# A change to a kernel

A Trainium2 kernel in Tile. Each change is traced through the code before it is run; then its result is given, and at the end why.

## The inputs

From the reference program:

~~~python
kernel_name = 'mk_adaln_d2_jaxref_r8_933be4'
~~~

The reference program's inputs, by name, type and shape:

~~~text
L0_attn_x: float32 [4, 1024, 128]
L0_attn_Wq: float32 [128, 128]
L0_attn_bq: float32 [128]
L0_attn_Wk: float32 [128, 128]
L0_attn_bk: float32 [128]
L0_attn_Wv: float32 [128, 128]
L0_attn_bv: float32 [128]
L0_attn_Wo: float32 [128, 128]
L0_attn_bo: float32 [128]
L0_ffn_gate_w: float32 [16, 128]
L0_ffn_gate_bias: float32 [16]
L0_ffn_w1: float32 [16, 64, 128]
L0_ffn_w2: float32 [16, 128, 64]
L0_ffn_w3: float32 [16, 64, 128]
L0_ffn_ws1: float32 [64, 128]
L0_ffn_ws2: float32 [128, 64]
L0_ffn_ws3: float32 [64, 128]
L0_c: float32 [4, 128]
L0_wmod: float32 [128, 768]
L1_attn_w_qkv: float32 [384, 128]
L1_attn_w_out: float32 [128, 128]
L1_ffn_wqkv: float32 [2, 128, 1536]
L1_ffn_q_scale: float32 [2, 64]
L1_ffn_k_scale: float32 [2, 64]
L1_ffn_wo: float32 [2, 512, 128]
L1_ffn_ln_g: float32 [2, 128]
L1_ffn_ln_b: float32 [2, 128]
L1_ffn_w1: float32 [2, 128, 682]
L1_ffn_b1: float32 [2, 682]
L1_ffn_w2: float32 [2, 341, 128]
L1_ffn_b2: float32 [2, 128]
L1_c: float32 [4, 128]
L1_wmod: float32 [128, 768]
~~~

## The kernel

This version passes the check below. Parts that the changes do not touch are left out, as marked.

~~~python
from contextlib import ExitStack
import numpy as np
import concourse.bass as bass
import concourse.tile as tile
from concourse import mybir
from concourse._compat import with_exitstack
from concourse.masks import make_identity
F32 = mybir.dt.float32
BF16 = mybir.dt.bfloat16
AF = mybir.ActivationFunctionType
ALU = mybir.AluOpType
AX = mybir.AxisListType
PSUM = bass.MemoryType.PSUM
P = 128
B, N, D = 4, 1024, 128
NT = N // P
BLK = 512
NB = N // BLK
NEG = -1.0e30
H0 = 16
E, INTER, TOPK, NG, TOPG = 16, 64, 4, 4, 2
PREFIX = 16
HEADS, DH, DEPTH = 8, 64, 2
HID = 341
CH = (128, 128, 85)
V_BO, V_LG, V_LB, V_B1, V_B2, V_END = 0, 1, 3, 5, 17, 19
C1_END = 1360
R_BQ, R_BV, R_GB, R_QK, R_END = 0, 128, 256, 272, 272 + 2 * 2 * DH
def staggered(units):
    live = []
    for u in units:
        live.append(u)
        live = [x for x in live if next(x, u) is None]
    while live:
        live = [x for x in live if next(x, live) is None]
@with_exitstack
def adaln_blocks(ctx: ExitStack, tc: tile.TileContext, a: dict, out: bass.AP):
    nc = tc.nc
    pe, act, dve, pool = nc.tensor, nc.scalar, nc.vector, nc.gpsimd
    cp = ctx.enter_context(tc.tile_pool(name="const", bufs=1))
    res = ctx.enter_context(tc.tile_pool(name="res", bufs=1))
    def const(name, shape, dtype=F32):
        return cp.tile(shape, dtype, tag=name, name=name)
    def const0(name, shape):
        return c0.tile(shape, F32, tag=name, name=name)
    def bc(ap, shape):
        return ap.unsqueeze(len(ap.shape)).to_broadcast(shape)
    hp = ctx.enter_context(tc.tile_pool(name="hT", bufs=1))
    ctx0 = ctx.enter_context(ExitStack())
    c0 = ctx0.enter_context(tc.tile_pool(name="const0", bufs=1))
    xp = ctx0.enter_context(tc.tile_pool(name="xin", bufs=2))
    xin = []
    def load_x(b):
        t = xp.tile([P, NT, D], F32, tag="xin", name=f"xin{b}")
        nc.sync.dma_start(out=t, in_=a["x"][b * N : (b + 1) * N, :].rearrange("(t p) d -> p t d", p=P))
        xin.append(t)
# ... lines 57 to 71 left out
    hm16, hm4 = hm[:, 0:H0], hm[:, H0 : H0 + 4]
# ... lines 73 to 75 left out
    identb = const("identb", [P, P], BF16)
# ... lines 77 to 83 left out
    xT = [res.tile([P, N], F32, tag=f"xT{b}", name=f"xT{b}") for b in range(B)]
    mods = []
    with tc.tile_pool(name="modps", bufs=2, space=PSUM) as mp:
        sc = const("sc", [P, 2, B])
        act.activation(sc, cT, AF.Silu)
        for blk in range(2):
            ps = mp.tile([P, 6, B], F32, tag="mod", name=f"modps{blk}")
# ... lines 91 to 96 left out
            for j in (2, 5):
                sgn = cp.tile([P, B], F32, tag=f"sgn{blk}{j}", name=f"sgn{blk}{j}")
                dve.tensor_scalar(sgn, m[:, j, :], 0.0, 2.0, ALU.is_ge, ALU.mult)
                mag = cp.tile([P, B], F32, tag=f"mag{blk}{j}", name=f"mag{blk}{j}")
# ... lines 101 to 105 left out
    def layernorm(pp, wp, src, dst, scale, bias, name):
        mean = pp.tile([P, BLK], F32, tag="ln", name=f"mean_{name}")
        pe.matmul(mean, lhsT=avg, rhs=src, start=True, stop=True)
        xc = wp.tile([P, BLK], F32, tag="xc", name=f"xc_{name}")
        dve.tensor_tensor(xc, src, mean, ALU.subtract)
        sq = wp.tile([P, BLK], F32, tag="sq", name=f"sq_{name}")
        act.activation(sq, xc, AF.Square)
        yield
        var = pp.tile([P, BLK], F32, tag="ln", name=f"var_{name}")
        for i in range(4):
            pe.matmul(var[:, i : i + 1], lhsT=sq[:, i * P : (i + 1) * P], rhs=avg[:, 0:1], start=True, stop=True)
        sd = wp.tile([P, 4], F32, tag="sd", name=f"sd_{name}")
        act.activation(sd, var[:, 0:4], AF.Sqrt, bias=eps)
        dve.reciprocal(sd, sd)
        dg = wp.tile([P, 4, P], F32, tag="dg", name=f"dg_{name}")
# ... lines 121 to 123 left out
        rstd = pp.tile([P, BLK], F32, tag="ln", name=f"rstd_{name}")
# ... lines 125 to 127 left out
    def ln_all(src, jscale, jbias, m, pp, wp, name, before=None):
        hs = [hp.tile([P, N], F32, tag=f"hT{b}", name=f"{name}{b}") for b in range(B)]
        def units():
            for b in range(B):
                for k in range(NB):
                    s = slice(k * BLK, (k + 1) * BLK)
                    if before is not None:
                        before(b, k)
                    yield layernorm(
                        pp, wp, src[b][:, s], hs[b][:, s], m[:, jscale, b : b + 1], m[:, jbias, b : b + 1], f"{name}_{b}_{k}"
                    )
        staggered(units())
        return hs
    m = mods[0]
    with tc.tile_pool(name="p0", bufs=4, space=PSUM) as pp, tc.tile_pool(name="w0", bufs=3) as wp:
        def to_features(b, k):
            if k == 0 and b + 2 < B:
                load_x(b + 2)
            tp = pp.tile([P, BLK], F32, tag="tr", name=f"xtr_{b}_{k}")
            for i in range(4):
                pe.transpose(tp[:, i * P : (i + 1) * P], xin[b][:, 4 * k + i, :], ident)
            dve.tensor_copy(xT[b][:, k * BLK : (k + 1) * BLK], tp)
        hT = ln_all(xT, 1, 0, m, pp, wp, "h0", to_features)
# ... lines 151 to 164 left out
    wqkv1 = const("wqkv1", [P, 3, D])
    nc.scalar.dma_start(out=wqkv1, in_=a["wqkv1"])
    wout1 = const("wout1", [P, D])
# ... lines 168 to 183 left out
    with tc.tile_pool(name="mkp", bufs=1) as wp:
        mk32 = wp.tile([P, 2 * P], F32, tag="mk32", name="mk32")
        nc.sync.dma_start(out=mk32, in_=a["masks"])
        dve.tensor_copy(mk.rearrange("p i k -> p (i k)"), mk32)
        c32 = wp.tile([P, C1_END], F32, tag="c32", name="c32")
        nc.sync.dma_start(out=c32, in_=a["cb1"])
        dve.tensor_copy(cb1, c32)
    mks = cb1[:, 0:224].rearrange("p (v k) -> p v k", v=2)
    rk, eh, mt = cb1[:, 224:352], cb1[:, 352:480], cb1[:, 480:576]
    mt0 = cb1[:, 576:960].rearrange("p (c k) -> p c k", c=4)
    eg = cb1[:, 960:1216].rearrange("p (g k) -> p g k", g=2)
    rg, mg = cb1[:, 1216:1344], cb1[:, 1344:1360]
    s_attn = float((8.0**0.5) ** -0.25)
    with (
        tc.tile_pool(name="p1a", bufs=2, space=PSUM) as pqv,
        tc.tile_pool(name="p1b", bufs=2, space=PSUM) as pmid,
        tc.tile_pool(name="p1c", bufs=2, space=PSUM) as pctx,
        tc.tile_pool(name="w1a", bufs=3) as wp,
    ):
        gabo = const("gabo", [P, B])
        dve.tensor_scalar(gabo, m[:, 2, :], cols[:, V_BO : V_BO + 1], None, ALU.mult)
        def linear(b, k, qT, cps):
            nm = f"{b}_{k}"
            ps = pqv.tile([P, 4, 2, D], F32, tag="qv", name=f"qv_{nm}")
# ... lines 208 to 210 left out
            q = wp.tile([P, 4, D], F32, tag="q", name=f"q_{nm}")
            dve.tensor_tensor(q, ps[:, :, 0, :], rows[:, R_BQ : R_BQ + D].unsqueeze(1).to_broadcast([P, 4, D]), ALU.add)
            v = wp.tile([P, 4, D + 1], F32, tag="v", name=f"v_{nm}")
# ... lines 214 to 216 left out
            red = wp.tile([P, 4 * H0], F32, tag="red", name=f"red_{nm}")
# ... lines 218 to 221 left out
            sm = wp.tile([P, 4 * H0], F32, tag="sm", name=f"sm_{nm}")
# ... lines 223 to 225 left out
            ek = wp.tile([P, 4, D], F32, tag="ek", name=f"ek_{nm}")
            act.activation(ek, q, AF.Exp)
            yield
            tp = pmid.tile([P, BLK], F32, tag="mid", name=f"qtr_{nm}")
# ... lines 230 to 236 left out
            rs = wp.tile([P, 1], F32, tag="rs", name=f"rs_{b}")
            dve.reciprocal(rs, cps[:, D : D + 1])
            cx = wp.tile([P, H0, 8], F32, tag="cx", name=f"cx_{b}")
# ... lines 240 to 242 left out
            tp = pmid.tile([P, BLK], F32, tag="mid", name=f"cxtr_{b}")
            pe.transpose(tp[:, 0:P], cx.rearrange("p h e -> p (h e)"), ident)
            cxT = wp.tile([P, D], F32, tag="cxT", name=f"cxT_{b}")
            act.copy(cxT, tp[:, 0:P])
            yield
            mps = pmid.tile([P, BLK], F32, tag="mid", name=f"mps_{b}")
            pe.matmul(mps[:, 0:D], lhsT=cxT, rhs=wo0, start=True, stop=True)
            mo = wp.tile([P, D], F32, tag="mo", name=f"mo_{b}")
            act.copy(mo, mps[:, 0:D])
            yield
            for n in range(NB):
                s = slice(n * BLK, (n + 1) * BLK)
                ops = pmid.tile([P, BLK], F32, tag="mid", name=f"o0_{b}_{n}")
                pe.matmul(ops, lhsT=mo, rhs=qT[:, s], start=True, stop=True)
                og = wp.tile([P, BLK], F32, tag="og", name=f"og_{b}_{n}")
                act.activation(og, ops, AF.Identity, bias=gabo[:, b : b + 1], scale=m[:, 2, b : b + 1])
                pool.tensor_tensor(xT[b][:, s], xT[b][:, s], og, ALU.add)
        def linear_units():
            for b in range(B):
                qT = wp.tile([P, N], F32, tag="qT", name=f"qT0_{b}")
                cps = pctx.tile([P, D + 1], F32, tag="ctx", name=f"ctx_{b}")
                for k in range(NB):
                    yield linear(b, k, qT, cps)
        staggered(linear_units())
    with tc.tile_pool(name="p2", bufs=4, space=PSUM) as pp, tc.tile_pool(name="w2a", bufs=3) as wp:
        hT = ln_all(xT, 4, 3, m, pp, wp, "h1")
    with (
        tc.tile_pool(name="p3", bufs=1, space=PSUM) as pgate,
        tc.tile_pool(name="p4", bufs=2, space=PSUM) as pp,
        tc.tile_pool(name="p4y", bufs=1, space=PSUM) as py,
        tc.tile_pool(name="w3", bufs=2) as wr,
        tc.tile_pool(name="w4", bufs=3) as wp,
    ):
        triE = tri[:, 0 : E * E].unsqueeze(1).to_broadcast([P, NT, E * E])
        triG = tri[:, E * E :].unsqueeze(1).to_broadcast([P, NT, NG * NG])
        def rank(vals, n, tri_b, nm):
            own, other = vals.unsqueeze(3).to_broadcast([P, NT, n, n]), vals.unsqueeze(2).to_broadcast([P, NT, n, n])
            eq = wr.tile([P, NT, n, n], F32, tag=f"eq{n}", name=f"eq{n}_{nm}")
            gt = wr.tile([P, NT, n, n], F32, tag=f"gt{n}", name=f"gt{n}_{nm}")
# ... lines 282 to 287 left out
            r = wr.tile([P, NT, n], F32, tag=f"rank{n}", name=f"rank{n}_{nm}")
# ... lines 289 to 291 left out
        def route(b):
            lg = pgate.tile([P, NT, E], F32, tag="gate", name=f"gate_{b}")
            for t in range(NT):
                pe.matmul(lg[:, t, :], lhsT=hT[b][:, t * P : (t + 1) * P], rhs=wgate, start=True, stop=True)
            so = wr.tile([P, NT, E], F32, tag="so", name=f"so_{b}")
            act.activation(so, lg, AF.Sigmoid)
            sb = wr.tile([P, NT, E], F32, tag="sb", name=f"sb_{b}")
            dve.tensor_tensor(sb, so, rows[:, R_GB : R_GB + E].unsqueeze(1).to_broadcast([P, NT, E]), ALU.add)
            gm = wr.tile([P, NT, NG], F32, tag="gm", name=f"gm_{b}")
# ... lines 301 to 303 left out
            pen = wr.tile([P, NT, NG], F32, tag="pen", name=f"pen_{b}")
# ... lines 305 to 310 left out
            cb = wr.tile([P, NT, E], F32, tag="comb", name=f"comb{b}")
            dve.scalar_tensor_tensor(cb, re, float(TOPK), so, ALU.is_lt, ALU.mult)
            combs[b] = cb
        def experts(b, k, c, y):
# ... lines 315 to 320 left out
            h1 = pp.tile([P, BLK], F32, tag="h1", name=f"h1_{nm}")
            pe.matmul(h1[:r], lhsT=wa, rhs=hT[b][:, s], start=True, stop=True)
            h3 = pp.tile([P, BLK], F32, tag="h3", name=f"h3_{nm}")
            pe.matmul(h3[:r], lhsT=wb, rhs=hT[b][:, s], start=True, stop=True)
            u = wp.tile([P, BLK], F32, tag="u", name=f"u_{nm}")
            act.activation(u[:r], h1[:r], AF.Silu)
            g = wp.tile([P, BLK], F32, tag="g", name=f"g_{nm}")
            dve.tensor_tensor(g[:r], u[:r], h3[:r], ALU.mult)
            if not shared:
                ce = wp.tile([P, 4, 2, INTER], F32, tag="ce", name=f"ce_{nm}")
                w = combs[b][:, 4 * k : 4 * k + 4, 2 * c : 2 * c + 2]
                pool.tensor_copy(ce, bc(w, [P, 4, 2, INTER]))
                cw = pp.tile([P, BLK], F32, tag="cw", name=f"cw_{nm}")
# ... lines 334 to 340 left out
        def expert_units():
            route(0)
            for b in range(B):
                for k in range(NB):
                    if k == NB - 1 and b + 1 < B:
                        route(b + 1)
                    y = py.tile([P, BLK], F32, tag="y", name=f"y_{b}_{k}")
                    for c in range(E // 2 + 1):
                        yield experts(b, k, c, y)
# ... lines 350 to 352 left out
    with tc.tile_pool(name="p5", bufs=4, space=PSUM) as pp, tc.tile_pool(name="w5", bufs=3) as wp:
        hT = ln_all(xT, 1, 0, m, pp, wp, "h2")
    scale1 = float(1.0 / np.sqrt(np.float32(8.0)))
    KB = 32
    W3 = 3 * KB
    NC = N // KB
    with (
        tc.tile_pool(name="p6s", bufs=4, space=PSUM) as pS,
        tc.tile_pool(name="p6t", bufs=2, space=PSUM) as pT,
        tc.tile_pool(name="p6o", bufs=1, space=PSUM) as pO,
        tc.tile_pool(name="p6m", bufs=1, space=PSUM) as pM,
        tc.tile_pool(name="w6b", bufs=2) as wb,
        tc.tile_pool(name="w6", bufs=3) as wp,
    ):
        hm32, hm64 = hx[:, 0:32], hx[:, 32:96]
        def attend1(b):
            q1 = wb.tile([P, N], F32, tag="q", name=f"q1_{b}")
            kt = wb.tile([P, N], F32, tag="k", name=f"k1_{b}", bufs=1)
            kx = wb.tile([P, NC, 4, KB], F32, tag="kx", name=f"kx_{b}")
            kg = wb.tile([P, H0, PREFIX], F32, tag="kg", name=f"kg_{b}")
            nmt = wb.tile([P, N + 2 * KB], BF16, tag="nmt", name=f"nmt_{b}")
            pool.memset(nmt[:, N:], 0.0)
            for k in range(NB):
                s = slice(k * BLK, (k + 1) * BLK)
                qp = pM.tile([P, BLK], F32, tag="mid", name=f"qp_{b}_{k}")
                pe.matmul(qp, lhsT=wqkv1[:, 0, :], rhs=hT[b][:, s], start=True, stop=True)
                act.activation(q1[:, s], qp, AF.Copy, scale=scale1)
                kp = pM.tile([P, BLK], F32, tag="mid", name=f"kp_{b}_{k}")
                pe.matmul(kp, lhsT=wqkv1[:, 1, :], rhs=hT[b][:, s], start=True, stop=True)
                dve.tensor_copy(kt[:, s], kp)
                for i in range(4):
                    c0 = 16 * k + 4 * i
                    pool.tensor_tensor(
                        kx[:, c0 : c0 + 4],
                        kt[:, c0 * KB : (c0 + 4) * KB].rearrange("p (c k) -> p c k", k=KB).unsqueeze(2).to_broadcast([P, 4, 4, KB]),
                        hm4.unsqueeze(1).unsqueeze(3).to_broadcast([P, 4, 4, KB]),
                        ALU.mult,
                    )
                if k == 0:
                    pool.tensor_tensor(
                        kg, kt[:, 0:PREFIX].unsqueeze(1).to_broadcast([P, H0, PREFIX]), bc(hm16, [P, H0, PREFIX]), ALU.mult
                    )
            vp = pM.tile([P, D], F32, tag="mid", name=f"vgp_{b}")
            hr = wb.tile([P, 8, PREFIX], F32, tag="hrg", name=f"hrg_{b}")
            pool.tensor_copy(hr, hT[b][:, 0:PREFIX].unsqueeze(1).to_broadcast([P, 8, PREFIX]))
            pe.matmul(vp, lhsT=hr.rearrange("p h k -> p (h k)"), rhs=wqkv1[:, 2, :], start=True, stop=True)
            vg = wb.tile([P, 2, 64], F32, tag="vg", name=f"vg_{b}")
            dve.tensor_tensor(vg, vp.rearrange("p (g c) -> p g c", g=2), hm64.unsqueeze(1).to_broadcast([P, 2, 64]), ALU.mult)
            vbs, pts, pgs = {}, {}, {}
            HB = 256
            def values(t):
                hr = wp.tile([P, 4, 4, KB], F32, tag="hr", name=f"hr_{b}_{t}")
                pool.tensor_copy(hr, hT[b][:, t * P : (t + 1) * P].rearrange("p (c k) -> p c k", k=KB).unsqueeze(2).to_broadcast([P, 4, 4, KB]))
                vp = pM.tile([P, 4, D], F32, tag="mid", name=f"vp_{b}_{t}")
                for c in range(4):
                    pe.matmul(vp[:, c, :], lhsT=hr[:, c].rearrange("p h k -> p (h k)"), rhs=wqkv1[:, 2, :], start=True, stop=True)
                v = wp.tile([P, 16, 32], F32, tag="vb", name=f"vb_{b}_{t}", bufs=5)
                dve.tensor_tensor(v, vp.rearrange("p c (j e) -> p (c j) e", e=32), hm32.unsqueeze(1).to_broadcast([P, 16, 32]), ALU.mult)
                vbs[t] = v
            def maxima(t):
                nt = f"{b}_{t}"
                S = [pS.tile([P, 4, W3 + PREFIX], F32, tag="s", name=f"s_{nt}_{j}") for j in range(4)]
                for j in range(4):
                    pe.matmul(S[j], lhsT=identb, rhs=mks[:, min(t, 1), :].unsqueeze(1).to_broadcast([P, 4, W3 + PREFIX]), start=True, stop=False)
                for a in range(4):
                    i = 4 * t + a
                    lo = max(0, 2 - i)
                    for j in range(4):
                        rw = slice(32 * j, 32 * j + 32)
                        o = S[j][32 * a : 32 * a + 32, :, lo * KB : W3].rearrange("p h (c k) -> p h c k", k=KB)
                        pe.matmul(
                            o,
                            lhsT=q1[rw, i * KB : (i + 1) * KB],
                            rhs=kx[rw, i - 2 + lo : i + 1].rearrange("p c h k -> p h c k"),
                            start=False,
                            stop=False,
                        )
                for j in range(4):
                    rw = slice(32 * j, 32 * j + 32)
                    pe.matmul(S[j][:, :, W3:], lhsT=q1[rw, t * P : (t + 1) * P], rhs=kg[rw, 4 * j : 4 * j + 4, :], start=False, stop=True)
                mx = wp.tile([P, H0], F32, tag="mx", name=f"mx_{nt}")
                for j in range(4):
                    dve.tensor_reduce(mx[:, 4 * j : 4 * j + 4], S[j], AX.X, ALU.max, negate=True)
                nm = wp.tile([P, 4, 2, H0], BF16, tag="nm", name=f"nm_{nt}")
                mxb = mx.unsqueeze(1).to_broadcast([P, 4, H0])
                dve.tensor_copy(nm[:, :, 0, :], mxb)
                dve.tensor_tensor(nm[:, :, 1, :], mxb, nm[:, :, 0, :], ALU.subtract)
                tp = pM.tile([P, P], BF16, tag="mid", name=f"nmtr_{nt}")
                pe.transpose(tp, nm.rearrange("p r l h -> p (r l h)"), identb)
                act.copy(nmt[:, t * P : (t + 1) * P], tp)
            def weights(t):
                nt = f"{b}_{t}"
                for jp in (0, 2):
                    T = {}
                    for j in (jp, jp + 1):
                        rw = slice(32 * j, 32 * j + 32)
                        T[j] = pT.tile([P, 4, W3], F32, tag="t", name=f"t_{nt}_{j}")
                        if t == 0:
                            m0 = mt0[rw]
                        else:
                            m0 = mt[rw].unsqueeze(1).to_broadcast([32, 4, W3])
                        pe.matmul(T[j], lhsT=rk[rw], rhs=m0, start=True, stop=False)
                    for j in (jp, jp + 1):
                        rw = slice(32 * j, 32 * j + 32)
                        win = nmt[rw, t * P : t * P + W3]
                        win = bass.AP(tensor=win.tensor, offset=win.offset, ap=[win.ap[0], [KB, 4], [1, W3]])
                        pe.matmul(T[j], lhsT=eh[rw], rhs=win, start=False, stop=False)
                    for c in range(4):
                        q0 = (4 * t + c) * KB
                        w = min(W3, N - q0)
                        for j in (jp, jp + 1):
                            rw = slice(32 * j, 32 * j + 32)
                            pe.matmul(T[j][:, c, 0:w], lhsT=kx[rw, 4 * t + c].rearrange("p h k -> p (h k)"), rhs=q1[rw, q0 : q0 + w], start=False, stop=(c == 3))
                    for j in (jp, jp + 1):
                        pt = wp.tile([P, 4, W3], F32, tag="pt", name=f"pt_{nt}_{j}", bufs=20)
                        act.activation(pt, T[j], AF.Exp)
                        pts[t, j] = pt
            def prefix(m):
                s = slice(m * HB, (m + 1) * HB)
                G = pT.tile([P, 2, HB], F32, tag="t", name=f"g_{b}_{m}")
                for g in range(2):
                    pe.matmul(G[:, g, :], lhsT=kg[:, 8 * g : 8 * g + 8, :].rearrange("p h k -> p (h k)"), rhs=q1[:, s], start=True, stop=False)
                    pe.matmul(G[:, g, :], lhsT=eg[0:32, g, :], rhs=nmt[0:32, s], start=False, stop=(m > 0))
                    if m == 0:
                        pe.matmul(G[:, g, 0:PREFIX], lhsT=rg[0:PREFIX], rhs=mg[0:PREFIX], start=False, stop=True)
                pg = wp.tile([P, 2, HB], F32, tag="pg", name=f"pg_{b}_{m}", bufs=2)
                act.activation(pg, G, AF.Exp)
                pgs[m] = pg
            def outputs(m, os):
                O = pO.tile([P, 2, HB], F32, tag="o", name=f"o_{b}_{m}")
                at = (m % 2) * HB
                for x in range(2):
                    for g in range(2):
                        pe.matmul(O[64 * g : 64 * g + 64, x, :], lhsT=hm64 if x else vg[:, g, :], rhs=pgs[m][:, g, :], start=(x == 0), stop=False, skip_group_check=True)
                cs = [c for c in range(8 * m - 2, 8 * m + 8) if c >= 0]
                for c in cs:
                    lo, hi = max(c * KB, m * HB), min(c * KB + W3, (m + 1) * HB)
                    for x in range(2):
                        for j in range(4):
                            pe.matmul(
                                O[32 * j : 32 * j + 32, x, lo - m * HB : hi - m * HB],
                                lhsT=hm32 if x else vbs[c // 4][:, 4 * (c % 4) + j, :],
                                rhs=pts[c // 4, j][:, c % 4, lo - c * KB : hi - c * KB],
                                start=False,
                                stop=(c == cs[-1]),
                                skip_group_check=True,
                            )
                rs = wp.tile([P, HB], F32, tag="rs", name=f"rs_{b}_{m}", bufs=2)
                dve.reciprocal(rs, O[:, 1, :])
                dve.tensor_tensor(os[:, at : at + HB], O[:, 0, :], rs, ALU.mult)
            maxima(0)
            os = None
            for t in range(NT):
                if t + 1 < NT:
                    maxima(t + 1)
                values(t)
                weights(t)
                if t % 2 == 0:
                    continue
                m = t // 2
                if m % 2 == 0:
                    os = wb.tile([P, BLK], F32, tag="os", name=f"os_{b}_{t}")
                prefix(m)
                outputs(m, os)
                if m % 2 == 0:
                    continue
                k = m // 2
                s = slice(k * BLK, (k + 1) * BLK)
                yp = pM.tile([P, BLK], F32, tag="mid", name=f"y1_{b}_{k}")
                pe.matmul(yp, lhsT=wout1, rhs=os, start=True, stop=True)
                dve.scalar_tensor_tensor(xT[b][:, s], yp, mods[1][:, 2, b : b + 1], xT[b][:, s], ALU.mult, ALU.add)
        for b in range(B):
            attend1(b)
    with tc.tile_pool(name="p7", bufs=4, space=PSUM) as pp, tc.tile_pool(name="w7", bufs=3) as wp:
        yT = ln_all(xT, 4, 3, m, pp, wp, "h3")
    def shifted(wp, b, nm):
        h = wp.tile([P, N], F32, tag="hs", name=f"hs_{nm}")
        pool.memset(h[64:128, 0:1], 0.0)
        dve.tensor_copy(h[0:64, :], yT[b][0:64, :])
        dve.tensor_copy(h[64:128, 1:N], yT[b][64:128, 0 : N - 1])
        return h
    for l in range(DEPTH):
        wqkv, wo, w1l, w2l = wl[l]
        with (
            tc.tile_pool(name=f"p8s{l}", bufs=3, space=PSUM) as pscore,
            tc.tile_pool(name=f"p8m{l}", bufs=5, space=PSUM) as pmid,
            tc.tile_pool(name=f"w8t{l}", bufs=1) as wt,
            tc.tile_pool(name=f"w8r{l}", bufs=6) as ring,
            tc.tile_pool(name=f"w8{l}", bufs=2) as wp,
        ):
            ab = wt.tile([P, 2, NT, 2, DH], F32, tag="ab", name=f"ab_{l}")
# ... lines 544 to 555 left out
            def project(b, t, w, hs):
                nt = f"{l}_{b}_{t}_{w}"
                ps = pmid.tile([P, BLK], F32, tag="mid", name=f"qk_{nt}")
                pe.matmul(ps, lhsT=hs[:, t * P : (t + 1) * P], rhs=wqkv[:, w, :], start=True, stop=True)
                ph = ps.rearrange("p (h e) -> p h e", e=DH)
                sq = wp.tile([P, HEADS, DH], F32, tag="sq", name=f"sq_{nt}")
                act.activation(sq, ph, AF.Square)
                rn = wp.tile([P, HEADS], F32, tag="rn", name=f"rn_{nt}", bufs=4)
# ... lines 564 to 567 left out
                qn = wp.tile([P, HEADS, DH], F32, tag="qn", name=f"qn_{nt}", bufs=4)
                dve.tensor_tensor(qn, ph, bc(rn, [P, HEADS, DH]), ALU.mult)
                rb = wp.tile([P, HEADS, DH], F32, tag="rb", name=f"rb_{nt}", bufs=3)
# ... lines 571 to 579 left out
                tp = pmid.tile([P, BLK], F32, tag="mid", name=f"qktr_{nt}")
                for i in range(4):
                    pe.transpose(tp[:, i * P : (i + 1) * P], qf[:, i * P : (i + 1) * P], ident)
                o = ring.tile([P, 4, P], F32, tag=f"qk{w}", name=f"qkT_{nt}")
                act.copy(o.rearrange("p i q -> p (i q)"), tp)
                kept[b, t, w] = o
            def values(b, t, hs):
                nt = f"{l}_{b}_{t}"
                ps = pmid.tile([P, BLK], F32, tag="mid", name=f"v_{nt}")
                pe.matmul(ps, lhsT=hs[:, t * P : (t + 1) * P], rhs=wqkv[:, 2, :], start=True, stop=True)
                v = ring.tile([P, HEADS, DH + 1], F32, tag="v", name=f"vs_{nt}")
                pool.memset(v[:, :, DH : DH + 1], 1.0)
                act.copy(v[:, :, 0:DH], ps.rearrange("p (h e) -> p h e", e=DH))
                ve = ring.tile([P, HEADS, DH + 1], F32, tag="ve", name=f"ve_{nt}")
                pool.tensor_copy(ve[0:64], v[0:64])
                if t == 0:
                    pool.memset(ve[64:128], 0.0)
                else:
                    pool.tensor_copy(ve[64:128], kept[b, t - 1, "v"][64:128])
                kept[b, t, "v"], kept[b, t, "ve"] = v, ve
                yield
            def attend(b, t, j):
# ... lines 602 to 604 left out
                S = pscore.tile([P, 4, P], F32, tag="s", name=f"s_{nt}")
# ... lines 606 to 614 left out
                nmx = wp.tile([P, 4], F32, tag="nmx", name=f"nmx_{nt}", bufs=4)
                dve.tensor_reduce(nmx, S, AX.X, ALU.max)
                dve.tensor_scalar(nmx, nmx, -8.0, None, ALU.mult)
                pr = wp.tile([P, 4, P], F32, tag="pr", name=f"pr_{nt}", bufs=3)
# ... lines 619 to 622 left out
                tp = pmid.tile([P, BLK], F32, tag="mid", name=f"ptr_{nt}")
                for h in range(4):
                    pe.transpose(tp[:, h * P : (h + 1) * P], pr[:, h, :], ident)
                pt = wp.tile([P, 4, P], F32, tag="pt", name=f"pt_{nt}", bufs=3)
# ... lines 627 to 629 left out
                o = pmid.tile([P, BLK], F32, tag="mid", name=f"o_{nt}")
# ... lines 631 to 635 left out
                rs = wp.tile([P, 4, 1], F32, tag="rs", name=f"rs_{nt}", bufs=4)
                dve.reciprocal(rs, o[:, :, DH : DH + 1])
                if j == 0:
                    kept[b, t, "o"] = wp.tile([P, 4, 2, DH], F32, tag="on", name=f"on_{nt}", bufs=3)
# ... lines 640 to 644 left out
                tp = pmid.tile([P, BLK], F32, tag="mid", name=f"otr_{nt}")
# ... lines 646 to 648 left out
                if i == 0:
                    kept[b, "os"] = wp.tile([P, 4, BLK], F32, tag="os", name=f"os_{nt}")
# ... lines 651 to 656 left out
                yp = pmid.tile([P, BLK], F32, tag="mid", name=f"yp_{nt}")
# ... lines 658 to 676 left out
        with (
            tc.tile_pool(name=f"p9l{l}", bufs=2, space=PSUM) as pp,
            tc.tile_pool(name=f"p9{l}", bufs=2, space=PSUM) as pag,
            tc.tile_pool(name=f"w9h{l}", bufs=1) as whn,
            tc.tile_pool(name=f"w9{l}", bufs=3) as wp,
        ):
            hn = [whn.tile([P, N], F32, tag=f"hn{b}", name=f"hn{l}_{b}") for b in range(B)]
            def norm_units():
                for b in range(B):
                    hs = shifted(wp, b, f"m{l}_{b}")
                    for k in range(NB):
                        s = slice(k * BLK, (k + 1) * BLK)
                        lg, lb = cols[:, V_LG + l : V_LG + l + 1], cols[:, V_LB + l : V_LB + l + 1]
                        yield layernorm(pp, wp, hs[:, s], hn[b][:, s], lg, lb, f"m{l}_{b}_{k}")
            def mlp(b, k, j, r, y):
                s = slice(k * BLK, (k + 1) * BLK)
                nm = f"{l}_{b}_{k}_{j}"
                ap = pag.tile([P, BLK], F32, tag="a", name=f"a_{nm}")
                pe.matmul(ap[:r], lhsT=w1l[:, j * P : j * P + r], rhs=hn[b][:, s], start=True, stop=True)
                gp = pag.tile([P, BLK], F32, tag="g", name=f"gm_{nm}")
                pe.matmul(gp[:r], lhsT=w1l[:, HID + j * P : HID + j * P + r], rhs=hn[b][:, s], start=True, stop=True)
                ba, bg = V_B1 + 6 * l + j, V_B1 + 6 * l + 3 + j
                g = wp.tile([P, BLK], F32, tag="ge", name=f"ge_{nm}")
                act.activation(g[:r], gp[:r], AF.Gelu, bias=cols[:r, bg : bg + 1])
                u = wp.tile([P, BLK], F32, tag="um", name=f"um_{nm}")
# ... lines 702 to 706 left out
            def mlp_units():
                for b in range(B):
                    for k in range(NB):
                        y = pag.tile([P, BLK], F32, tag="y", name=f"ym{l}_{b}_{k}")
                        for j, r in enumerate(CH):
                            yield mlp(b, k, j, r, y)
            staggered(norm_units())
            staggered(mlp_units())
    with tc.tile_pool(name="p10", bufs=4, space=PSUM) as pp, tc.tile_pool(name="w10", bufs=3) as wp:
        for b in range(B):
            for k in range(NB):
                s = slice(k * BLK, (k + 1) * BLK)
                dve.scalar_tensor_tensor(xT[b][:, s], yT[b][:, s], m[:, 5, b : b + 1], xT[b][:, s], ALU.mult, ALU.add)
                tp = pp.tile([P, BLK], F32, tag="tr", name=f"otr_{b}_{k}")
                for i in range(4):
                    pe.transpose(tp[:, i * P : (i + 1) * P], xT[b][:, k * BLK + i * P : k * BLK + (i + 1) * P], ident)
                o = wp.tile([P, 4, D], F32, tag="o", name=f"out_{b}_{k}")
# ... lines 724 to 726 left out
def _masks():
    p = np.arange(P)[:, None]
    s = np.arange(P)[None, :]
    even = np.where(s < 64, s, s - 128)
    key = np.where(p < 64, even, s)
    out = []
    for first in (True, False):
        ok = (p >= key) & (p - key <= 64)
        if first:
            ok &= key >= 0
        out.append(np.where(ok, 0.0, NEG))
    return np.concatenate(out, 1).astype(np.float32)
# ... lines 739 to 764 left out
def _own_head():
    p = np.arange(P)[:, None]
    return np.concatenate([p // n == np.arange(w)[None, :] // 8 for n, w in ((32, 32), (16, 64))], 1).astype(np.float32)
def _head_masks():
    p = np.arange(P)[:, None]
    parts = [p // 8 == np.arange(H0)[None, :], (p // 8) % 4 == np.arange(4)[None, :]]
    return np.concatenate(parts, 1).astype(np.float32)
def _tri():
    parts = [(np.arange(n)[None, :] < np.arange(n)[:, None]).reshape(-1) for n in (E, NG)]
    return np.concatenate(parts)[None, :].astype(np.float32)
# ... lines 775 to 783 left out
    scale = base[None, :] ** power[:, None]
    scale = np.concatenate([scale, scale], -1)
# ... lines 786 to 838 left out
def kernel(**inputs):
# ... lines 840 to 843 left out
    aps = {
        k: nc.dram_tensor(f"in_{k}", list(v.shape), mybir.dt.from_np(v.dtype), kind="ExternalInput").ap() for k, v in arrays.items()
    }
    out = nc.dram_tensor("out_0", [B * N, D], F32, kind="ExternalOutput").ap()
# ... lines 848 to 852 left out
~~~

## The check

Each version is built for the chip and then run in the instruction-level simulator with its race detector on. The run must end, and the outputs must be finite and agree with the reference within bounds. A version can fail by a data race, a semaphore race, a deadlock, NaN or inf, wrong values, a read of memory that it has not written, or a refusal by the build. The simulator fills memory that was never written with NaN and refuses most reads of bytes that still belong to an earlier tile. Tile gives a tile its slot at its first write; tiles of one tag take their slots in the order in which the code first writes them, while other ready work may be reordered; a deadlock over slots is found when the kernel is built. The race detector takes semaphore waits and drains, with what follows from them, as order. Queue order serves between TensorE's matmuls and transposes, except in the row-tile case below; on another engine it does not order a compute instruction's write after an earlier compute instruction's read, whatever the distance. It also counts as data races, when nothing orders them, two engines on one PSUM bank and 32-partition quadrant, reads included; two matmuls from different row tiles of one tiling mode into one bank and quadrant; and two Pool instructions in which different Q7 cores both read or both write the same 16 partitions, the cores being counted from each operand's start partition. A wait on an engine's compute instruction covers its earlier compute instructions. Most reads of SBUF or PSUM bytes last written under another tensor's name are refused, padding included.

## Change 1, to the kernel above

~~~diff
--- before.py
+++ after.py
@@ -356,6 +356,7 @@
     KB = 32
     W3 = 3 * KB
     NC = N // KB
+    NG8 = B * NT
     with (
         tc.tile_pool(name="p6s", bufs=4, space=PSUM) as pS,
         tc.tile_pool(name="p6t", bufs=2, space=PSUM) as pT,
@@ -363,166 +364,189 @@
         tc.tile_pool(name="p6m", bufs=1, space=PSUM) as pM,
         tc.tile_pool(name="w6b", bufs=2) as wb,
         tc.tile_pool(name="w6", bufs=3) as wp,
+        tc.manual_schedule(engines={mybir.EngineType.PE}),
     ):
         hm32, hm64 = hx[:, 0:32], hx[:, 32:96]
-        def attend1(b):
-            q1 = wb.tile([P, N], F32, tag="q", name=f"q1_{b}")
-            kt = wb.tile([P, N], F32, tag="k", name=f"k1_{b}", bufs=1)
-            kx = wb.tile([P, NC, 4, KB], F32, tag="kx", name=f"kx_{b}")
-            kg = wb.tile([P, H0, PREFIX], F32, tag="kg", name=f"kg_{b}")
-            nmt = wb.tile([P, N + 2 * KB], BF16, tag="nmt", name=f"nmt_{b}")
-            pool.memset(nmt[:, N:], 0.0)
-            for k in range(NB):
-                s = slice(k * BLK, (k + 1) * BLK)
-                qp = pM.tile([P, BLK], F32, tag="mid", name=f"qp_{b}_{k}")
-                pe.matmul(qp, lhsT=wqkv1[:, 0, :], rhs=hT[b][:, s], start=True, stop=True)
-                act.activation(q1[:, s], qp, AF.Copy, scale=scale1)
-                kp = pM.tile([P, BLK], F32, tag="mid", name=f"kp_{b}_{k}")
-                pe.matmul(kp, lhsT=wqkv1[:, 1, :], rhs=hT[b][:, s], start=True, stop=True)
-                dve.tensor_copy(kt[:, s], kp)
-                for i in range(4):
-                    c0 = 16 * k + 4 * i
-                    pool.tensor_tensor(
-                        kx[:, c0 : c0 + 4],
-                        kt[:, c0 * KB : (c0 + 4) * KB].rearrange("p (c k) -> p c k", k=KB).unsqueeze(2).to_broadcast([P, 4, 4, KB]),
-                        hm4.unsqueeze(1).unsqueeze(3).to_broadcast([P, 4, 4, KB]),
-                        ALU.mult,
-                    )
-                if k == 0:
-                    pool.tensor_tensor(
-                        kg, kt[:, 0:PREFIX].unsqueeze(1).to_broadcast([P, H0, PREFIX]), bc(hm16, [P, H0, PREFIX]), ALU.mult
-                    )
-            vp = pM.tile([P, D], F32, tag="mid", name=f"vgp_{b}")
+        kept = {}
+        def queries(b, k):
+            s = slice(k * BLK, (k + 1) * BLK)
+            if k == 0:
+                kept[b, "q"] = wb.tile([P, N], F32, tag="q", name=f"q1_{b}")
+            qp = pM.tile([P, BLK], F32, tag="mid", name=f"qp_{b}_{k}")
+            pe.matmul(qp, lhsT=wqkv1[:, 0, :], rhs=hT[b][:, s], start=True, stop=True)
+            act.activation(kept[b, "q"][:, s], qp, AF.Copy, scale=scale1)
+        def keys(b, k):
+            s = slice(k * BLK, (k + 1) * BLK)
+            if k == 0:
+                kept[b, "kx"] = wb.tile([P, NC, 4, KB], F32, tag="kx", name=f"kx_{b}")
+                kept[b, "kg"] = wb.tile([P, H0, PREFIX], F32, tag="kg", name=f"kg_{b}")
+                kept[b, "nmt"] = wb.tile([P, N + 2 * KB], BF16, tag="nmt", name=f"nmt_{b}")
+                pool.memset(kept[b, "nmt"][:, N:], 0.0)
+            kx, kg = kept[b, "kx"], kept[b, "kg"]
+            kp = pM.tile([P, BLK], F32, tag="mid", name=f"kp_{b}_{k}")
+            pe.matmul(kp, lhsT=wqkv1[:, 1, :], rhs=hT[b][:, s], start=True, stop=True)
+            kt = wb.tile([P, BLK], F32, tag="k", name=f"k1_{b}_{k}")
+            dve.tensor_copy(kt, kp)
+            if k == 0:
+                pool.tensor_tensor(kg, kt[:, 0:PREFIX].unsqueeze(1).to_broadcast([P, H0, PREFIX]), bc(hm16, [P, H0, PREFIX]), ALU.mult)
+            for i in range(4):
+                c0 = 16 * k + 4 * i
+                pool.tensor_tensor(
+                    kx[:, c0 : c0 + 4],
+                    kt[:, i * P : (i + 1) * P].rearrange("p (c k) -> p c k", k=KB).unsqueeze(2).to_broadcast([P, 4, 4, KB]),
+                    hm4.unsqueeze(1).unsqueeze(3).to_broadcast([P, 4, 4, KB]),
+                    ALU.mult,
+                )
+        def prefix_values(b):
             hr = wb.tile([P, 8, PREFIX], F32, tag="hrg", name=f"hrg_{b}")
             pool.tensor_copy(hr, hT[b][:, 0:PREFIX].unsqueeze(1).to_broadcast([P, 8, PREFIX]))
+            vp = pM.tile([P, D], F32, tag="mid", name=f"vgp_{b}")
             pe.matmul(vp, lhsT=hr.rearrange("p h k -> p (h k)"), rhs=wqkv1[:, 2, :], start=True, stop=True)
             vg = wb.tile([P, 2, 64], F32, tag="vg", name=f"vg_{b}")
             dve.tensor_tensor(vg, vp.rearrange("p (g c) -> p g c", g=2), hm64.unsqueeze(1).to_broadcast([P, 2, 64]), ALU.mult)
-            vbs, pts, pgs = {}, {}, {}
-            HB = 256
-            def values(t):
-                hr = wp.tile([P, 4, 4, KB], F32, tag="hr", name=f"hr_{b}_{t}")
-                pool.tensor_copy(hr, hT[b][:, t * P : (t + 1) * P].rearrange("p (c k) -> p c k", k=KB).unsqueeze(2).to_broadcast([P, 4, 4, KB]))
-                vp = pM.tile([P, 4, D], F32, tag="mid", name=f"vp_{b}_{t}")
-                for c in range(4):
-                    pe.matmul(vp[:, c, :], lhsT=hr[:, c].rearrange("p h k -> p (h k)"), rhs=wqkv1[:, 2, :], start=True, stop=True)
-                v = wp.tile([P, 16, 32], F32, tag="vb", name=f"vb_{b}_{t}", bufs=5)
-                dve.tensor_tensor(v, vp.rearrange("p c (j e) -> p (c j) e", e=32), hm32.unsqueeze(1).to_broadcast([P, 16, 32]), ALU.mult)
-                vbs[t] = v
-            def maxima(t):
-                nt = f"{b}_{t}"
-                S = [pS.tile([P, 4, W3 + PREFIX], F32, tag="s", name=f"s_{nt}_{j}") for j in range(4)]
-                for j in range(4):
-                    pe.matmul(S[j], lhsT=identb, rhs=mks[:, min(t, 1), :].unsqueeze(1).to_broadcast([P, 4, W3 + PREFIX]), start=True, stop=False)
-                for a in range(4):
-                    i = 4 * t + a
-                    lo = max(0, 2 - i)
-                    for j in range(4):
-                        rw = slice(32 * j, 32 * j + 32)
-                        o = S[j][32 * a : 32 * a + 32, :, lo * KB : W3].rearrange("p h (c k) -> p h c k", k=KB)
-                        pe.matmul(
-                            o,
-                            lhsT=q1[rw, i * KB : (i + 1) * KB],
-                            rhs=kx[rw, i - 2 + lo : i + 1].rearrange("p c h k -> p h c k"),
-                            start=False,
-                            stop=False,
-                        )
+            kept[b, "vg"] = vg
+        def values(b, t):
+            hr = wp.tile([P, 4, 4, KB], F32, tag="hr", name=f"hr_{b}_{t}")
+            pool.tensor_copy(hr, hT[b][:, t * P : (t + 1) * P].rearrange("p (c k) -> p c k", k=KB).unsqueeze(2).to_broadcast([P, 4, 4, KB]))
+            vp = pM.tile([P, 4, D], F32, tag="mid", name=f"vp_{b}_{t}")
+            for c in range(4):
+                pe.matmul(vp[:, c, :], lhsT=hr[:, c].rearrange("p h k -> p (h k)"), rhs=wqkv1[:, 2, :], start=True, stop=True)
+            v = wp.tile([P, 16, 32], F32, tag="vb", name=f"vb_{b}_{t}", bufs=4)
+            dve.tensor_tensor(v, vp.rearrange("p c (j e) -> p (c j) e", e=32), hm32.unsqueeze(1).to_broadcast([P, 16, 32]), ALU.mult)
+            kept[b, t, "v"] = v
+        def scores(b, t):
+            nt = f"{b}_{t}"
+            q1, kx, kg = kept[b, "q"], kept[b, "kx"], kept[b, "kg"]
+            S = [pS.tile([P, 512], F32, tag="s", name=f"s_{nt}_{j}") for j in range(4)]
+            sv = [x[:, 0 : 4 * (W3 + PREFIX)].rearrange("p (h k) -> p h k", h=4) for x in S]
+            for j in range(4):
+                pe.matmul(sv[j], lhsT=identb, rhs=mks[:, min(t, 1), :].unsqueeze(1).to_broadcast([P, 4, W3 + PREFIX]), start=True, stop=False)
+            for a in range(4):
+                i = 4 * t + a
+                lo = max(0, 2 - i)
                 for j in range(4):
                     rw = slice(32 * j, 32 * j + 32)
-                    pe.matmul(S[j][:, :, W3:], lhsT=q1[rw, t * P : (t + 1) * P], rhs=kg[rw, 4 * j : 4 * j + 4, :], start=False, stop=True)
-                mx = wp.tile([P, H0], F32, tag="mx", name=f"mx_{nt}")
-                for j in range(4):
-                    dve.tensor_reduce(mx[:, 4 * j : 4 * j + 4], S[j], AX.X, ALU.max, negate=True)
-                nm = wp.tile([P, 4, 2, H0], BF16, tag="nm", name=f"nm_{nt}")
-                mxb = mx.unsqueeze(1).to_broadcast([P, 4, H0])
-                dve.tensor_copy(nm[:, :, 0, :], mxb)
-                dve.tensor_tensor(nm[:, :, 1, :], mxb, nm[:, :, 0, :], ALU.subtract)
-                tp = pM.tile([P, P], BF16, tag="mid", name=f"nmtr_{nt}")
-                pe.transpose(tp, nm.rearrange("p r l h -> p (r l h)"), identb)
-                act.copy(nmt[:, t * P : (t + 1) * P], tp)
-            def weights(t):
-                nt = f"{b}_{t}"
-                for jp in (0, 2):
-                    T = {}
-                    for j in (jp, jp + 1):
-                        rw = slice(32 * j, 32 * j + 32)
-                        T[j] = pT.tile([P, 4, W3], F32, tag="t", name=f"t_{nt}_{j}")
-                        if t == 0:
-                            m0 = mt0[rw]
-                        else:
-                            m0 = mt[rw].unsqueeze(1).to_broadcast([32, 4, W3])
-                        pe.matmul(T[j], lhsT=rk[rw], rhs=m0, start=True, stop=False)
-                    for j in (jp, jp + 1):
-                        rw = slice(32 * j, 32 * j + 32)
-                        win = nmt[rw, t * P : t * P + W3]
-                        win = bass.AP(tensor=win.tensor, offset=win.offset, ap=[win.ap[0], [KB, 4], [1, W3]])
-                        pe.matmul(T[j], lhsT=eh[rw], rhs=win, start=False, stop=False)
-                    for c in range(4):
-                        q0 = (4 * t + c) * KB
-                        w = min(W3, N - q0)
-                        for j in (jp, jp + 1):
-                            rw = slice(32 * j, 32 * j + 32)
-                            pe.matmul(T[j][:, c, 0:w], lhsT=kx[rw, 4 * t + c].rearrange("p h k -> p (h k)"), rhs=q1[rw, q0 : q0 + w], start=False, stop=(c == 3))
-                    for j in (jp, jp + 1):
-                        pt = wp.tile([P, 4, W3], F32, tag="pt", name=f"pt_{nt}_{j}", bufs=20)
-                        act.activation(pt, T[j], AF.Exp)
-                        pts[t, j] = pt
-            def prefix(m):
-                s = slice(m * HB, (m + 1) * HB)
-                G = pT.tile([P, 2, HB], F32, tag="t", name=f"g_{b}_{m}")
+                    pe.matmul(
+                        sv[j][32 * a : 32 * a + 32, :, lo * KB : W3].rearrange("p h (c k) -> p h c k", k=KB),
+                        lhsT=q1[rw, i * KB : (i + 1) * KB],
+                        rhs=kx[rw, i - 2 + lo : i + 1].rearrange("p c h k -> p h c k"),
+                        start=False,
+                        stop=False,
+                    )
+            for j in range(4):
+                rw = slice(32 * j, 32 * j + 32)
+                pe.matmul(sv[j][:, :, W3:], lhsT=q1[rw, t * P : (t + 1) * P], rhs=kg[rw, 4 * j : 4 * j + 4, :], start=False, stop=True)
+            mx = wp.tile([P, H0], F32, tag="mx", name=f"mx_{nt}")
+            for j in range(4):
+                dve.tensor_reduce(mx[:, 4 * j : 4 * j + 4], sv[j], AX.X, ALU.max, negate=True)
+            nm = wp.tile([P, 4, 2, H0], BF16, tag="nm", name=f"nm_{nt}")
+            mxb = mx.unsqueeze(1).to_broadcast([P, 4, H0])
+            dve.tensor_copy(nm[:, :, 0, :], mxb)
+            dve.tensor_tensor(nm[:, :, 1, :], mxb, nm[:, :, 0, :], ALU.subtract)
+            kept[b, t, "nm"] = nm, S[3]
+        def maxima(b, t):
+            nm, S = kept[b, t, "nm"]
+            tp = S[:, 448:512].bitcast(BF16)
+            pe.transpose(tp, nm.rearrange("p r l h -> p (r l h)"), identb)
+            act.copy(kept[b, "nmt"][:, t * P : (t + 1) * P], tp)
+        def weights(b, t, js):
+            nt = f"{b}_{t}"
+            q1, kx, nmt = kept[b, "q"], kept[b, "kx"], kept[b, "nmt"]
+            T = {}
+            for j in js:
+                rw = slice(32 * j, 32 * j + 32)
+                T[j] = pT.tile([P, 4, W3], F32, tag="t", name=f"t_{nt}_{j}")
+                m0 = mt0[rw] if t == 0 else mt[rw].unsqueeze(1).to_broadcast([32, 4, W3])
+                pe.matmul(T[j], lhsT=rk[rw], rhs=m0, start=True, stop=False)
+            for j in js:
+                rw = slice(32 * j, 32 * j + 32)
+                win = nmt[rw, t * P : t * P + W3]
+                win = bass.AP(tensor=win.tensor, offset=win.offset, ap=[win.ap[0], [KB, 4], [1, W3]])
+                pe.matmul(T[j], lhsT=eh[rw], rhs=win, start=False, stop=False)
+            for c in range(4):
+                q0 = (4 * t + c) * KB
+                w = min(W3, N - q0)
+                for j in js:
+                    rw = slice(32 * j, 32 * j + 32)
+                    pe.matmul(T[j][:, c, 0:w], lhsT=kx[rw, 4 * t + c].rearrange("p h k -> p (h k)"), rhs=q1[rw, q0 : q0 + w], start=False, stop=(c == 3))
+            for j in js:
+                pt = wp.tile([P, 4, W3], F32, tag="pt", name=f"pt_{nt}_{j}", bufs=14)
+                act.activation(pt, T[j], AF.Exp)
+                kept[b, t, "p", j] = pt
+        def prefix(b, t):
+            s = slice(t * P, (t + 1) * P)
+            q1, kg, nmt = kept[b, "q"], kept[b, "kg"], kept[b, "nmt"]
+            G = kept.pop("go", None)
+            if G is None:
+                G = pO.tile([P, 4, P], F32, tag="o", name=f"o_{b}_{t}_x")
+            G = G[:, 2:4, :]
+            for g in range(2):
+                pe.matmul(G[:, g, :], lhsT=kg[:, 8 * g : 8 * g + 8, :].rearrange("p h k -> p (h k)"), rhs=q1[:, s], start=True, stop=False)
+                pe.matmul(G[:, g, :], lhsT=eg[0:32, g, :], rhs=nmt[0:32, s], start=False, stop=(t > 0))
+                if t == 0:
+                    pe.matmul(G[:, g, 0:PREFIX], lhsT=rg[0:PREFIX], rhs=mg[0:PREFIX], start=False, stop=True)
+            pg = wp.tile([P, 2, P], F32, tag="pg", name=f"pg_{b}_{t}")
+            act.activation(pg, G, AF.Exp)
+            kept[b, t, "pg"] = pg
+        def outputs(b, t):
+            O = pO.tile([P, 4, P], F32, tag="o", name=f"o_{b}_{t}")
+            kept["go"] = O
+            for x in range(2):
                 for g in range(2):
-                    pe.matmul(G[:, g, :], lhsT=kg[:, 8 * g : 8 * g + 8, :].rearrange("p h k -> p (h k)"), rhs=q1[:, s], start=True, stop=False)
-                    pe.matmul(G[:, g, :], lhsT=eg[0:32, g, :], rhs=nmt[0:32, s], start=False, stop=(m > 0))
-                    if m == 0:
-                        pe.matmul(G[:, g, 0:PREFIX], lhsT=rg[0:PREFIX], rhs=mg[0:PREFIX], start=False, stop=True)
-                pg = wp.tile([P, 2, HB], F32, tag="pg", name=f"pg_{b}_{m}", bufs=2)
-                act.activation(pg, G, AF.Exp)
-                pgs[m] = pg
-            def outputs(m, os):
-                O = pO.tile([P, 2, HB], F32, tag="o", name=f"o_{b}_{m}")
-                at = (m % 2) * HB
+                    pe.matmul(
+                        O[64 * g : 64 * g + 64, x, :], lhsT=hm64 if x else kept[b, "vg"][:, g, :], rhs=kept[b, t, "pg"][:, g, :],
+                        start=(x == 0), stop=False, skip_group_check=True,
+                    )
+            cs = [c for c in range(4 * t - 2, 4 * t + 4) if c >= 0]
+            for c in cs:
+                lo, hi = max(c * KB, t * P), min(c * KB + W3, (t + 1) * P)
                 for x in range(2):
-                    for g in range(2):
-                        pe.matmul(O[64 * g : 64 * g + 64, x, :], lhsT=hm64 if x else vg[:, g, :], rhs=pgs[m][:, g, :], start=(x == 0), stop=False, skip_group_check=True)
-                cs = [c for c in range(8 * m - 2, 8 * m + 8) if c >= 0]
-                for c in cs:
-                    lo, hi = max(c * KB, m * HB), min(c * KB + W3, (m + 1) * HB)
-                    for x in range(2):
-                        for j in range(4):
-                            pe.matmul(
-                                O[32 * j : 32 * j + 32, x, lo - m * HB : hi - m * HB],
-                                lhsT=hm32 if x else vbs[c // 4][:, 4 * (c % 4) + j, :],
-                                rhs=pts[c // 4, j][:, c % 4, lo - c * KB : hi - c * KB],
-                                start=False,
-                                stop=(c == cs[-1]),
-                                skip_group_check=True,
-                            )
-                rs = wp.tile([P, HB], F32, tag="rs", name=f"rs_{b}_{m}", bufs=2)
-                dve.reciprocal(rs, O[:, 1, :])
-                dve.tensor_tensor(os[:, at : at + HB], O[:, 0, :], rs, ALU.mult)
-            maxima(0)
-            os = None
-            for t in range(NT):
-                if t + 1 < NT:
-                    maxima(t + 1)
-                values(t)
-                weights(t)
-                if t % 2 == 0:
-                    continue
-                m = t // 2
-                if m % 2 == 0:
-                    os = wb.tile([P, BLK], F32, tag="os", name=f"os_{b}_{t}")
-                prefix(m)
-                outputs(m, os)
-                if m % 2 == 0:
-                    continue
-                k = m // 2
-                s = slice(k * BLK, (k + 1) * BLK)
-                yp = pM.tile([P, BLK], F32, tag="mid", name=f"y1_{b}_{k}")
-                pe.matmul(yp, lhsT=wout1, rhs=os, start=True, stop=True)
-                dve.scalar_tensor_tensor(xT[b][:, s], yp, mods[1][:, 2, b : b + 1], xT[b][:, s], ALU.mult, ALU.add)
-        for b in range(B):
-            attend1(b)
+                    for j in range(4):
+                        pe.matmul(
+                            O[32 * j : 32 * j + 32, x, lo - t * P : hi - t * P],
+                            lhsT=hm32 if x else kept[b, c // 4, "v"][:, 4 * (c % 4) + j, :],
+                            rhs=kept[b, c // 4, "p", j][:, c % 4, lo - c * KB : hi - c * KB],
+                            start=False, stop=(c == cs[-1]), skip_group_check=True,
+                        )
+            if t % 4 == 0:
+                kept[b, "os"] = wb.tile([P, BLK], F32, tag="os", name=f"os_{b}_{t}")
+            os = kept[b, "os"]
+            rs = wp.tile([P, P], F32, tag="rs", name=f"rs_{b}_{t}")
+            dve.reciprocal(rs, O[:, 1, :])
+            dve.tensor_tensor(os[:, (t % 4) * P : (t % 4 + 1) * P], O[:, 0, :], rs, ALU.mult)
+        def project_out(b, k):
+            s = slice(k * BLK, (k + 1) * BLK)
+            yp = pM.tile([P, BLK], F32, tag="mid", name=f"y1_{b}_{k}")
+            pe.matmul(yp, lhsT=wout1, rhs=kept[b, "os"], start=True, stop=True)
+            dve.scalar_tensor_tensor(xT[b][:, s], yp, mods[1][:, 2, b : b + 1], xT[b][:, s], ALU.mult, ALU.add)
+        def when(g, f, *args):
+            if 0 <= g < NG8:
+                f(*divmod(g, NT), *args)
+        for k in range(NB):
+            queries(0, k)
+            keys(0, k)
+        prefix_values(0)
+        scores(0, 0)
+        maxima(0, 0)
+        scores(0, 1)
+        for g in range(NG8 + 2):
+            b, t = divmod(g, NT)
+            ahead = b + 1 < B
+            when(g + 1, maxima)
+            when(g + 2, scores)
+            if ahead and t in (2, 4):
+                queries(b + 1, t // 2 - 1)
+            when(g, weights, (0, 1))
+            when(g - 1, outputs)
+            if ahead and t == 1:
+                prefix_values(b + 1)
+            when(g, weights, (2, 3))
+            when(g, values)
+            when(g, prefix)
+            if g % 4 == 1 and g > 4:
+                project_out((g - 5) // NT, (g - 5) % NT // 4)
+            if ahead and t in (3, 5):
+                keys(b + 1, t // 2 - 1)
     with tc.tile_pool(name="p7", bufs=4, space=PSUM) as pp, tc.tile_pool(name="w7", bufs=3) as wp:
         yT = ln_all(xT, 4, 3, m, pp, wp, "h3")
     def shifted(wp, b, nm):
~~~

### Trace

**1. The diff, in order.**
- `NG8 = B * NT` = 32 is added.
- The `with` gains `tc.manual_schedule(engines={mybir.EngineType.PE})`.
- `attend1` is split into `queries`, `keys`, `prefix_values`, `values`, `scores`, `maxima`, `weights`, `prefix`, `outputs`, `project_out`, with state in the dict `kept`.
- `kt` becomes `[P, BLK]` per half, tag `k`, two slots.
- S tiles become `[P, 512]` (a full bank), and the transposed maxima go into columns 448:512 of `S[3]`.
- `vb` goes from 5 slots to 4, and `pt` from 20 to 14.
- O becomes `[P, 4, P]`: columns 0:2 hold output and denominator, and 2:4 hold the next tile's G through `kept["go"]`.
- `os` is stored in `kept[b, "os"]`, renewed at `t % 4 == 0`, and read by `project_out`.
- A driver loop runs `g` from 0 to 33.

**2. PSUM space.** `pS` has 4 tiles of 2048 bytes, so 4 banks. `pT` has 2, `pO` has 1 and `pM` has 1. The total is 8 banks, and the Trainium skill gives 8 per partition. It fits exactly.

**3. S tiles and the transpose inside `S[3]`.** The score view takes 4 × (96 + 16) = 448 columns, so 448:512 is free: 64 fp32, or 128 bf16 columns after `bitcast(BF16)`. Does the transpose destroy scores still needed? It reads `nm`, which follows all four `tensor_reduce` calls, so the scores are already consumed. The skill says such a transpose clears the bank's bits and overwrites, with aligned pairs landing in place; 128 is even and the start is 4-byte aligned. The copy into `nmt` reads exactly those columns.

**4. Slots of tag `s` under fixed PE order.** The start is `scores(0,0)`, `maxima(0,0)`, `scores(0,1)`. Trip g=0 then runs `maxima(0,1)` before `scores(0,2)`. The fourth tile's last use is the copy in `maxima`, which precedes the next `scores` on PE. There is no cycle. The same holds in trip g=6: `maxima(0,7)`, then `scores(1,0)`.

**5. Next-batch inputs.** `scores(1,0)` runs at g=6. `queries(1,0)` and `queries(1,1)` come at g=2 and 4, `keys(1,0)` and `keys(1,1)` at g=3 and 5. All of `q`, `kx` and `kg` are written first. With two slots each, batch 2's tiles reuse batch 0's, whose last readers lie at g=7 (`weights`, `prefix`), before g=10. For `vg`, `prefix_values(2)` comes at g=9; batch 0's last `outputs` (tile 7) is at g=8. That is clear.

**6. The `nmt` window.** `weights(g)` reads columns t·128 to t·128+191, reaching 64 columns into tile t+1. `maxima(g+1)` stands first in the trip and writes them. At t=7 the columns beyond N are those of `pool.memset(kept[b, "nmt"][:, N:], 0.0)`, 64 wide. The reach matches.

**7. `pt` and `vb` slots.** At g, after `weights(g,(0,1))`, the live `pt` tiles are 4 of g−2, 4 of g−1 and 2 of g: ten. `outputs(g-1)` then frees those of g−2, and two more are added. Fourteen suffices. `vb` tile g may take the slot of g−4, whose last reader is `outputs(g-3)` in trip g−2. No deadlock arises.

**8. O and G in one bank.** At g=0, `prefix(0)` finds no `go` and makes tile `o_0_0_x`, using only columns 2:4. At g=1, `outputs(0)` takes the next tile after the Exp on G; then `prefix(1)` pops it and writes its 2:4 half. Its `start=True` clears the bank's bits, but the skill states that data stays, and the O matmuls have all been issued earlier on PE. Can PE write G while VectorE reads O in the same bank? Both belong to one tile, and Tile serialises two engines on a bank within a tensor. The x=1 output columns find clear bits after the x=0 start and overwrite. This sharing is sound.

**9. `os`, written in `outputs`, read in `project_out`.** The lines are:
`if t % 4 == 0: kept[b, "os"] = wb.tile([P, BLK], F32, tag="os", ...)`
`pe.matmul(yp, lhsT=wout1, rhs=kept[b, "os"], start=True, stop=True)`
Is the tile under `kept[b, "os"]` still the finished half when `project_out` runs? By hand for batch 0:
- g=1: `outputs(0,0)` makes `os_0_0`, writes columns 0:128.
- g=2, 3, 4: `outputs(0,1)`, `(0,2)`, `(0,3)` write up to column 512. `os_0_0` is now complete. At g=4 the test `g % 4 == 1` is false.
- g=5: `when(g - 1, outputs)` calls `outputs(0,4)`. Since 4 % 4 == 0, `kept[0, "os"]` is replaced by the new tile `os_0_4`, and only its columns 0:128 are written. Later in the same trip, `g % 4 == 1 and g > 4` holds, and `project_out((5-5)//8, (5-5)%8//4)` = `project_out(0, 0)`. It reads `kept[0, "os"]`, which is `os_0_4`, all 512 columns.

Columns 128:512 of `os_0_4` have no writer before this read: `outputs(0,5)` comes at g=6. Program order makes those later writes follow the read.

**10. Other trips of `project_out`.** At g=9, `outputs(1,0)` renews `kept[1, "os"]`, a different key, and `project_out(0,1)` reads the complete `os_0_4`. So the second half of every batch is right and the first half (g=5, 13, 21, 29) reads the wrong tile. Last trip g=33: (28//8, 28%8//4) = (3,1), correct.

**11. What the stale columns hold.** `os_0_4` is the second tile of tag `os`, with two slots. If the first is still held or freed, the chosen slot holds nothing of `os_0_4` in 128:512: either never-written bytes, bytes of a tile from an earlier pool, or those of `os_0_0`. The check refuses most reads of another tile's bytes, and unwritten bytes are likewise the fault of reading before writing. A quiet wrong value would need those bytes accepted, which the check likely excludes.

**12. Builder points.** `kept` is used again in the later local blocks, whose opening lines are left out; no guess is made. `manual_schedule` and `bitcast` are not shown elsewhere in the printed lines, and nothing printed contradicts them.

**13. Weighing.** Slots, PE order and the shared banks hold. One fault is certain on every schedule: `project_out(b, 0)` runs after `outputs(b, 4)` has replaced `kept[b, "os"]`, so the matmul takes three quarters of its moving operand from columns that the tile has not yet had written. It is first met at g=5. The forecast is a failure by a read of unwritten memory or of another tile's bytes, ahead of any comparison of values.

Verdict before the run: it reads memory that it has not written, or goes out of bounds (chance of passing: 3 in 100).

### Result

The version read memory that it had not written, or went out of bounds.

~~~text
RuntimeError: Attempt to read data for sbuf tensor os_0_4_3483 (id: 562) accessed memory that's potentially conflicting with
  - gt16_e2_1576 (line 281, id: 309)
~~~

## Trying a fix

Step 9 found this fault: `os_0_4` (id 562) is the replacement tile that `project_out(0, 0)` reads whole with one quarter written; its unwritten bytes still belong to `gt16_e2_1576` (line 281, id 309). The repair must keep each half's tile reachable until its projection.

~~~diff
--- before.py
+++ after.py
@@ -510,6 +510,6 @@
                         )
             if t % 4 == 0:
-                kept[b, "os"] = wb.tile([P, BLK], F32, tag="os", name=f"os_{b}_{t}")
-            os = kept[b, "os"]
+                kept[b, "os", 0 if t < 4 else 1] = wb.tile([P, BLK], F32, tag="os", name=f"os_{b}_{t}")
+            os = kept[b, "os", t // 4]
             rs = wp.tile([P, P], F32, tag="rs", name=f"rs_{b}_{t}")
             dve.reciprocal(rs, O[:, 1, :])
@@ -518,5 +518,5 @@
             s = slice(k * BLK, (k + 1) * BLK)
             yp = pM.tile([P, BLK], F32, tag="mid", name=f"y1_{b}_{k}")
-            pe.matmul(yp, lhsT=wout1, rhs=kept[b, "os"], start=True, stop=True)
+            pe.matmul(yp, lhsT=wout1, rhs=kept[b, "os", k], start=True, stop=True)
             dve.scalar_tensor_tensor(xT[b][:, s], yp, mods[1][:, 2, b : b + 1], xT[b][:, s], ALU.mult, ALU.add)
         def when(g, f, *args):
~~~

Each half has its own key, so `project_out(b, 0)` reads the tile completed by `outputs(b, 3)`. Two slots of tag `os` suffice: `os_0_0` is read at g=5 and its slot returns at g=9 for `os_1_0`; `os_0_4` is read at g=9 and replaced at g=13. Space and PE order are unchanged. The remaining risk is a fault in trips after g=5, chiefly at batch changes, which the first run did not reach. Chance of passing: 87 in 100.

The patched version passed the check.

The pass confirms that one key per half cures the read: `project_out` takes a finished tile in both halves, with the two slots of tag `os` as before. It gives up no part of the change. Both hunks ran together, so neither is proven alone. The patched version was not run on a chip. The printed lines show no other place to mend.

## Why change 1 failed

The deciding rule is the check's: most reads of bytes last written under another tensor's name are refused, this matmul's read of its moving operand among them. Tile orders accesses to the tile that the code names; it cannot tell that the dict key handed over the wrong one.

By the code a chip would be harmed too (not run): the wrong half and leftover bytes would be projected into `xT`. In the passing kernel `os` was local to `attend1`, and the projection ran before the next tile was made.

The trace in hindsight. Steps 9 and 10 decided it and hold: the replacement and the read fall in one trip, and the same slip recurs at g=13, 21 and 29. Step 11 left open whose bytes lie there; the message settles it for an earlier pool's tile. Step 12 left `manual_schedule` and `bitcast` open; the patched version keeps both and passes, so the builder takes them.

To carry over. When a software-pipelined loop moves a consumer after the producer's next call and passes tiles through a dict, run the trip where the key is rewritten by hand and check which tile the late read gets.
